# A change to a kernel

A Trainium2 kernel in Tile for eight cores. Each change is traced through the code before it is run; then its result is given, and at the end why.

## The inputs

From the reference program:

~~~python
kernel_name = 'mk_prb_d1_jaxref_r8_fd708a'
_drawn_inputs = setup_float32
def setup_float32(seed: int=0):
    np.random.seed(seed)
    _w = jnp.asarray
    def _L0_attn_setup():
        import jax, jax.numpy as jnp
        import numpy as np
        N_HEADS = 16
        LOCAL_WINDOW = 64
        ROPE_BASE = 10000.0
        def _rotate_half(x):
            x1 = x[..., 0::2]
            x2 = x[..., 1::2]
            return jnp.stack((-x2, x1), axis=-1).reshape(x.shape)
        def _rope_cache(T, hd, dtype):
            half = hd // 2
            inv_freq = 1.0 / ROPE_BASE ** (jnp.arange(half, dtype=dtype) / half)
            t = jnp.arange(T, dtype=dtype)
            freqs = t[:, None] * inv_freq[None, :]
            cos = jnp.repeat(jnp.cos(freqs), 2, axis=-1)
            sin = jnp.repeat(jnp.sin(freqs), 2, axis=-1)
            return (cos, sin)
        key = jax.random.key(0)
        k1, k2, k3, k4 = jax.random.split(key, 4)
        B, T, C = (2, 256, 128)
        x = jax.random.normal(k1, (B, T, C), dtype=jnp.float32)
        Wqkv = jax.random.normal(k2, (3 * C, C), dtype=jnp.float32) * 0.02
        Wproj = jax.random.normal(k3, (C, C), dtype=jnp.float32) * 0.02
        bproj = jax.random.normal(k4, (C,), dtype=jnp.float32) * 0.02
        return {'x': x, 'Wqkv': Wqkv, 'Wproj': Wproj, 'bproj': bproj}
    _L0_attn_in = _L0_attn_setup()
    def _L0_ffn_setup():
        import jax, jax.numpy as jnp
        import numpy as np
        NUM_EXPERTS = 8
        TOP_K = 2
        D = 128
        H = 4 * D
        B, S = (4, 256)
        key = jax.random.key(0)
        ks = jax.random.split(key, 8)
        s = 0.02
        return {'x': jax.random.normal(ks[0], (B, S, D), dtype=jnp.float32), 'gate_w': jax.random.normal(ks[1], (NUM_EXPERTS, D), dtype=jnp.float32) * s, 'gate_b': jnp.zeros((NUM_EXPERTS,), dtype=jnp.float32), 'w1': jax.random.normal(ks[2], (NUM_EXPERTS, D, H), dtype=jnp.float32) * s, 'b1': jnp.zeros((NUM_EXPERTS, H), dtype=jnp.float32), 'w2': jax.random.normal(ks[3], (NUM_EXPERTS, H, D), dtype=jnp.float32) * s, 'b2': jnp.zeros((NUM_EXPERTS, D), dtype=jnp.float32)}
    _L0_ffn_in = _L0_ffn_setup()
    _d = {'L0_attn_x': _L0_attn_in['x'], 'L0_attn_Wqkv': _L0_attn_in['Wqkv'], 'L0_attn_Wproj': _L0_attn_in['Wproj'], 'L0_attn_bproj': _L0_attn_in['bproj'], 'L0_ffn_gate_w': _L0_ffn_in['gate_w'], 'L0_ffn_gate_b': _L0_ffn_in['gate_b'], 'L0_ffn_w1': _L0_ffn_in['w1'], 'L0_ffn_b1': _L0_ffn_in['b1'], 'L0_ffn_w2': _L0_ffn_in['w2'], 'L0_ffn_b2': _L0_ffn_in['b2']}
    _x0 = _d['L0_attn_x']
    _d['L0_attn_x'] = jax.random.normal(jax.random.fold_in(jax.random.key(0), 1), (32, 256, 128), dtype=_x0.dtype)
    del _x0
    return _d
def setup_float32(seed=0):
    import zlib
    import numpy as np
    out = dict(_drawn_inputs(seed))
    spreads = {'L0_ffn_gate_b': (0.0, 0.1), 'L0_ffn_b1': (0.0, 0.48), 'L0_ffn_b2': (0.0, 0.1)}
    factors = {'L0_attn_Wqkv': 6.39, 'L0_attn_Wproj': 6.27, 'L0_attn_bproj': 2.773}
    for name, (base, spread) in spreads.items():
        noise = np.random.default_rng([zlib.crc32(name.encode()), seed]).standard_normal(out[name].shape)
        drawn = base * np.exp(spread * noise) if base else spread * noise
        out[name] = jnp.asarray(drawn.astype(out[name].dtype))
    for name, factor in factors.items():
        out[name] = (out[name] * factor).astype(out[name].dtype)
    return out
def setup_inputs():
    return {k: jnp.asarray(v).astype(jnp.bfloat16) for k, v in setup_float32(0).items()}
~~~

## The kernel

This version passes the check below.

~~~python
import numpy as np
import ml_dtypes
import concourse.bass as bass
from concourse import mybir
F32 = mybir.dt.float32
BF = mybir.dt.bfloat16
U32 = mybir.dt.uint32
ACT = mybir.ActivationFunctionType
OP = mybir.AluOpType
AX = mybir.AxisListType
NB = 4
T = 256
C = 128
TOK = NB * T
E = 8
NEG = -1e30
PE_T = mybir.EngineType.PE
def input_shard_spec():
    return {"L0_attn_x": (("core_a", "core_b", "hbm"), None, None)}
def _constants():
    p = np.arange(128)
    ident = np.eye(128)
    R = np.zeros((128, 128))
    for i in range(64):
        R[2 * i, 2 * i + 1] = -1.0
        R[2 * i + 1, 2 * i] = 1.0
    ca = np.concatenate([ident, R.T], 1).astype(ml_dtypes.bfloat16)
    id32 = (p[:, None] % 32 == np.arange(32)[None, :]).astype(float)
    bdones = (np.arange(32)[None, :] // 8 == (p // 32)[:, None]).astype(float)
    q = np.arange(96)
    k = (p % 32)[:, None]
    pat = np.where((q[None] >= k) & (q[None] <= k + 64), 0.0, NEG)
    cb = np.concatenate([id32, bdones, pat, pat, pat[:, :64], pat[:, :32]], 1).astype(ml_dtypes.bfloat16)
    half = 4
    inv = 1.0 / 10000.0 ** (np.arange(half) / half)
    fr = np.arange(T)[:, None] * inv[None]
    cosT = np.tile(np.repeat(np.cos(fr), 2, -1).T, (16, 1))
    sinT = np.tile(np.repeat(np.sin(fr), 2, -1).T, (16, 1))
    cs = np.concatenate([cosT, sinT], 1).astype(np.float32)
    hm = ((p[:, None] // 8) % 4 == np.arange(4)[None]).astype(float)
    m0 = (p[:, None] != 0).astype(float)
    io = np.tile(np.arange(8.0), 8)[None].repeat(128, 0)
    cf = np.concatenate([hm, m0, 1 - m0, np.full((128, 1), 1e-5), io], 1).astype(np.float32)
    return ca, cb, cs, cf
def kernel(tc, ins, outs):
    nc = tc.nc
    consts = [(nc.inline_tensor(a, n), a) for a, n in zip(_constants(), ("c_a", "c_b", "c_s", "c_f"))]
    zeros = nc.inline_tensor(np.zeros((E, 512), ml_dtypes.bfloat16), "c_z")
    out = outs[0]
    x, wqkv, wproj, bproj = (ins["L0_attn_" + n] for n in ("x", "Wqkv", "Wproj", "bproj"))
    gw, gb, w1, b1, w2, b2 = (ins["L0_ffn_" + n] for n in ("gate_w", "gate_b", "w1", "b1", "w2", "b2"))
    from contextlib import ExitStack
    with ExitStack() as st:
        sb = st.enter_context(tc.sbuf_pool(name="sb", bufs=1))
        wk = st.enter_context(tc.sbuf_pool(name="wk", bufs=3))
        ps = st.enter_context(tc.psum_pool(name="ps", bufs=2))
        nc.scalar.preload_act_table_set("natural_log_exp_and_others")
        ca, cb, cs, cf = (sb.tile(list(a.shape), BF if a.dtype != np.float32 else F32, name=n)
                          for (_, a), n in zip(consts, ("ca", "cb", "cs", "cf")))
        xs = sb.tile([128, NB, 2, C], BF, name="xs")
        wq = sb.tile([128, 3, C], BF, name="wq")
        wp = sb.tile([128, C], BF, name="wp")
        b2p = sb.tile([9, C], BF, name="b2p")
        gws = sb.tile([8, C], BF, name="gws")
        gbs = sb.tile([128, E], BF, name="gbs")
        w1r = sb.tile([128, E, 512], BF, name="w1r")
        w10 = sb.tile([128, E, 512], BF, name="w10")
        w1s = sb.tile([128, E, 512], BF, name="w1s")
        w2s = sb.tile([128, E, 4, C], BF, name="w2s")
        for b in range(2):
            nc.sync.dma_start(xs[:, 2 * b:2 * b + 2], x[2 * b:2 * b + 2].rearrange("b (p i) c -> p b i c", i=2))
        nc.scalar.dma_start(wq[:], wqkv.rearrange("(s o) c -> o s c", s=3))
        nc.scalar.dma_start(ca[:], consts[0][0][:, :])
        nc.sync.dma_start(cf[:], consts[3][0][:, :])
        nc.sync.dma_start(cs[:], consts[2][0][:, :])
        nc.sync.dma_start(cb[:], consts[1][0][:, :])
        nc.gpsimd.dma_start(gws[:], gw[:, :])
        nc.gpsimd.dma_start(gbs[:], gb[:].partition_broadcast(128))
        nc.gpsimd.dma_start(wp[:], wproj[:, :])
        nc.gpsimd.dma_start(b2p[0:8, :], b2[:, :])
        nc.gpsimd.dma_start(b2p[8:9, :], bproj[:].unsqueeze(0))
        nc.sync.dma_start(w1r[1:128], w1.rearrange("e d h -> d e h")[1:128])
        nc.gpsimd.dma_start(w1r[0:1], b1[:, :].unsqueeze(0))
        nc.gpsimd.dma_start(w10[0:1], zeros[:, :].unsqueeze(0))
        nc.sync.dma_start(w10[1:128], w1[:, 0, :].partition_broadcast(127))
        nc.sync.dma_start(w2s[:], w2.rearrange("e (p ch) d -> p e ch d", ch=4))
        ident = ca[:, 0:128]
        id32, bdones, mask = cb[:, 0:32], cb[:, 32:64], cb[:, 64:352]
        def bank(tag="ms", name="msb", shape=(128, 512), dt=F32):
            return ps.tile(list(shape), dt, tag=tag, name=name)
        mm = nc.tensor.matmul
        wqT = sb.tile([128, 2, 2, C], BF, name="wqT")
        hm = sb.tile([128, 4, 128], BF, name="hm")
        wvT = sb.tile([128, 4, C], BF, name="wvT")
        def prep_qk():
            pw = bank()
            for s in range(2):
                mm(pw[:, s * 256:(s + 1) * 256], wq[:, s], ca[:], start=True, stop=True)
            nc.scalar.copy(wqT[:].rearrange("p s r o -> p (s r o)"), pw[:])
        def prep_v():
            for c in range(4):
                nc.vector.tensor_scalar(hm[:, c], ident, cf[:, c:c + 1], None, op0=OP.mult)
            pw = bank()
            mm(pw[:], wq[:, 2], hm[:].rearrange("p c o -> p (c o)"), start=True, stop=True)
            nc.scalar.copy(wvT[:].rearrange("p s o -> p (s o)"), pw[:])
        st6 = sb.tile([128, 8, 6], F32, name="st6")
        mv = sb.tile([128, 8, 2], F32, name="mv")
        rstd = sb.tile([128, 8], F32, name="rstd")
        lv = sb.tile([128, 8], F32, name="lv")
        xn = sb.tile([128, 8, C], BF, name="xn")
        xnT = sb.tile([128, NB, 128, 2], BF, name="xnT")
        x1T = sb.tile([128, NB, 128, 2], BF, name="x1T")
        xnTf = xnT[:].rearrange("c b p i -> c (b p i)")
        x1Tf = x1T[:].rearrange("c b p i -> c (b p i)")
        qT = sb.tile([128, TOK], BF, name="qT")
        kT = sb.tile([128, TOK], BF, name="kT")
        km = sb.tile([128, 4, TOK], BF, name="km")
        vbd = sb.tile([128, 32, C], BF, name="vbd")
        w9 = sb.tile([128, 8, 9], F32, name="w9")
        w9T = sb.tile([9, 8, 128], BF, name="w9T")
        wpT = sb.tile([128, C], BF, name="wpT")
        gwT = sb.tile([128, E], BF, name="gwT")
        yT = sb.tile([128, TOK], BF, name="yT")
        acc = sb.tile([128, 8, C], F32, name="acc")
        def norm(b):
            for i in range(2):
                t = 2 * b + i
                nc.vector.bn_stats(st6[:, t], xs[:, b, i])
                nc.vector.bn_aggr(mv[:, t], st6[:, t:t + 1])
            tt = slice(2 * b, 2 * b + 2)
            nc.scalar.activation(lv[:, tt], mv[:, tt, 1], ACT.Ln, bias=cf[:, 6:7])
            nc.scalar.activation(rstd[:, tt], lv[:, tt], ACT.Exp, scale=-0.5)
            for i in range(2):
                t = 2 * b + i
                nc.vector.tensor_scalar(xn[:, t], xs[:, b, i], mv[:, t, 0:1], rstd[:, t:t + 1],
                                        op0=OP.subtract, op1=OP.mult)
        def transp(b):
            pt = bank("ms", "pt", (128, 2, 128), BF)
            for i in range(2):
                nc.tensor.transpose(pt[:, i], xn[:, 2 * b + i], ident)
            nc.vector.tensor_copy(xnT[:, b].rearrange("c p i -> c i p"), pt[:])
        def qk(b):
            sl = slice(b * T, b * T + T)
            for s, dst in ((1, kT), (0, qT)):
                p0 = bank("ms", "p0", (128, 2, 256))
                for r in range(2):
                    mm(p0[:, r], wqT[:, s, r], xnTf[:, sl], start=True, stop=True)
                t0 = wk.tile([128, 2, 256], BF, name="t0")
                nc.vector.tensor_tensor(t0[:], p0[:], cs[:].rearrange("p (r t) -> p r t", r=2), op=OP.mult)
                if s == 1:
                    nc.vector.tensor_tensor(dst[:, sl], t0[:, 0], t0[:, 1], op=OP.add)
                    for c in range(4):
                        eng = nc.vector if c < 2 else nc.gpsimd
                        eng.tensor_scalar(km[:, c, sl], kT[:, sl], cf[:, c:c + 1], None, op0=OP.mult)
                else:
                    nc.gpsimd.tensor_tensor(dst[:, sl], t0[:, 0], t0[:, 1], op=OP.add)
        def ones_row(b):
            sl = slice(b * T, b * T + T)
            nc.gpsimd.tensor_scalar(x1Tf[:, sl], xnTf[:, sl], cf[:, 4:5], cf[:, 5:6], op0=OP.mult, op1=OP.add)
        def sub_w1(es):
            for e in es:
                nc.gpsimd.tensor_tensor(w1s[:, e], w1r[:, e], w10[:, e], op=OP.subtract)
        def values(b):
            for j in range(2):
                pv = bank("ms", "pv")
                for kk in range(4):
                    kb = 8 * b + 4 * j + kk
                    for c in range(4):
                        mm(pv[32 * c:32 * c + 32, 128 * kk:128 * kk + 128], xnTf[:, 32 * kb:32 * kb + 32], wvT[:, c],
                           start=True, stop=True, skip_group_check=True)
                kb = 8 * b + 4 * j
                nc.scalar.copy(vbd[:, kb:kb + 4].rearrange("p k o -> p (k o)"), pv[:])
        def gates():
            pw = bank()
            mm(pw[:, 0:128], wp[:], ident, start=True, stop=True)
            mm(pw[:, 128:136], gws[:], ca[0:8, 0:8], start=True, stop=True)
            nc.vector.tensor_copy(wpT[:], pw[:, 0:128])
            nc.vector.tensor_copy(gwT[:], pw[:, 128:136])
            g8 = sb.tile([128, 8, E], F32, name="g8")
            pg = bank()
            for t in range(8):
                mm(pg[:, 8 * t:8 * t + 8], xnT[:, t // 2, :, t % 2], gwT[:], start=True, stop=True)
            nc.vector.tensor_tensor(g8[:], pg[:, 0:64].rearrange("p (t e) -> p t e", e=E),
                                    gbs[:].unsqueeze(1).to_broadcast([128, 8, E]), op=OP.add)
            m8 = sb.tile([128, 8, 8], F32, name="m8")
            i8 = sb.tile([128, 8, 8], U32, name="i8")
            for t in range(8):
                nc.vector.max(m8[:, t], g8[:, t])
                nc.vector.max_index(i8[:, t], m8[:, t], g8[:, t])
            i2 = sb.tile([128, 2, 8], F32, name="i2")
            dd = sb.tile([128, 8], F32, name="dd")
            ww = sb.tile([128, 2, 8], F32, name="ww")
            ed = sb.tile([128, 8], F32, name="ed")
            den2 = sb.tile([128, 8], F32, name="den2")
            nc.vector.tensor_tensor(dd[:], m8[:, :, 1], m8[:, :, 0], op=OP.subtract)
            nc.scalar.activation(ed[:], dd[:], ACT.Exp)
            nc.vector.tensor_copy(i2[:], i8[:, :, 0:2].rearrange("p t k -> p k t"))
            nc.vector.tensor_scalar(den2[:], ed[:], 1.0, None, op0=OP.add)
            nc.vector.reciprocal(ww[:, 0], den2[:])
            nc.vector.tensor_tensor(ww[:, 1], ww[:, 0], ed[:], op=OP.mult)
            io8 = cf[:, 7:71].rearrange("p (t e) -> p t e", e=8)
            eq = [sb.tile([128, 8, E], F32, name=f"eq{k}") for k in range(2)]
            for k in range(2):
                nc.vector.tensor_tensor(eq[k][:], io8, i2[:, k].unsqueeze(2).to_broadcast([128, 8, E]), op=OP.is_equal)
                nc.gpsimd.tensor_tensor(eq[k][:], eq[k][:], ww[:, k].unsqueeze(2).to_broadcast([128, 8, E]), op=OP.mult)
            nc.gpsimd.memset(w9[:, :, 8:9], 1.0)
            nc.gpsimd.tensor_tensor(w9[:, :, 0:8], eq[0][:], eq[1][:], op=OP.add)
            w9b = sb.tile([128, 8, 9], BF, name="w9b")
            nc.gpsimd.tensor_copy(w9b[:], w9[:])
            pwt = bank("ms", "pwt", (128, 8, 128), BF)
            for t in range(8):
                nc.tensor.transpose(pwt[0:9, t], w9b[:, t], ident)
            nc.vector.tensor_copy(w9T[:], pwt[0:9])
        scale = float(1.0 / np.sqrt(8.0))
        nosync = mybir.DependencyInfo(mybir.DependencyClass.NoSync, mybir.DependencyReason.DATA)
        def geom(hf):
            wd = [min(96, T - 32 * (4 * hf + kk)) for kk in range(4)]
            return wd, [sum(wd[:kk]) for kk in range(4)], sum(wd)
        def scores(b, hf):
            wd, of, W = geom(hf)
            P = wk.tile([128, 4, 384], BF, name="P")
            for gp in range(2):
                sc = bank("sc", "sc", (128, 2, 512))
                for c in range(4):
                    cr = slice(32 * c, 32 * c + 32)
                    for gl in range(2):
                        gr = slice(32 * (2 * gp + gl), 32 * (2 * gp + gl) + 32)
                        if hf == 0:
                            mm(sc[cr, gl, 0:W].rearrange("p (a w) -> p a w", a=4), id32[gr],
                               mask[gr, 0:96].unsqueeze(1).to_broadcast([32, 4, 96]), start=True, stop=False, skip_group_check=True)
                        else:
                            mm(sc[cr, gl, 0:W], id32[gr], mask[gr], start=True, stop=False, skip_group_check=True)
                for kk in range(4):
                    t0 = b * T + 32 * (4 * hf + kk)
                    for c in range(4):
                        cr = slice(32 * c, 32 * c + 32)
                        for gl in range(2):
                            gr = slice(32 * (2 * gp + gl), 32 * (2 * gp + gl) + 32)
                            mm(sc[cr, gl, of[kk]:of[kk] + wd[kk]], km[gr, c, t0:t0 + 32], qT[gr, t0:t0 + wd[kk]],
                               start=False, stop=(kk == 3), skip_group_check=True)
                nc.scalar.activation(P[:, 2 * gp:2 * gp + 2, 0:W], sc[:, :, 0:W], ACT.Exp, scale=scale)
            return P
        def attend(b, hf, P, av):
            wd, of, W = geom(hf)
            for kk in range(4):
                kb = 4 * hf + kk
                num = []
                for nd in range(2):
                    for g in range(4):
                        gr = slice(32 * g, 32 * g + 32)
                        rhs = P[:, g, of[kk]:of[kk] + wd[kk]]
                        o = av[gr, 256 * nd + 32 * kb:256 * nd + 32 * kb + wd[kk]]
                        if nd == 0:
                            num.append(mm(o, vbd[:, b * 8 + kb, gr], rhs, start=(kb == 0), stop=(kb == 7), skip_group_check=True))
                        else:
                            d = mm(o, bdones, rhs, start=False, stop=(kb == 7), skip_group_check=True)
                            if kb == 0:
                                tc.add_manual_dep(d.ins, num[g].ins.name, nosync, reason="bank bits")
        def finish_attention(b, av):
            ld = wk.tile([128, T], F32, name="ld")
            rd = wk.tile([128, T], F32, name="rd")
            nc.scalar.activation(ld[:], av[:, 256:512], ACT.Ln)
            nc.scalar.activation(rd[:], ld[:], ACT.Exp, scale=-1.0)
            nc.vector.tensor_tensor(yT[:, b * T:(b + 1) * T], av[:, 0:256], rd[:], op=OP.mult)
        def base(b):
            pb = bank("ms", "pb", (128, 2, 128))
            yv = yT[:, b * T:(b + 1) * T].rearrange("h (p i) -> h p i", i=2)
            for i in range(2):
                mm(pb[:, i], yv[:, :, i], wpT[:], start=True, stop=False)
                mm(pb[:, i], w9T[:, 2 * b + i], b2p[:], start=False, stop=True)
            nc.vector.tensor_tensor(acc[:, 2 * b:2 * b + 2], pb[:], acc[:, 2 * b:2 * b + 2], op=OP.add)
        st.enter_context(tc.manual_schedule(engines={mybir.EngineType.Pool, mybir.EngineType.PE}))
        av2 = ps.tile([128, 2, 512], F32, tag="av", name="av2", bufs=1)
        Ps = {}
        def S(b, hf):
            Ps[b, hf] = scores(b, hf)
        def A(b, hf):
            attend(b, hf, Ps[b, hf], av2[:, b % 2])
            if hf == 1:
                finish_attention(b, av2[:, b % 2])
        norm(0)
        prep_qk()
        transp(0)
        norm(1)
        qk(0)
        prep_v()
        transp(1)
        values(0)
        S(0, 0)
        qk(1)
        norm(2)
        S(0, 1)
        A(0, 0)
        values(1)
        transp(2)
        S(1, 0)
        A(0, 1)
        qk(2)
        norm(3)
        S(1, 1)
        A(1, 0)
        values(2)
        transp(3)
        S(2, 0)
        A(1, 1)
        qk(3)
        S(2, 1)
        ones_row(0)
        sub_w1(range(0, 2))
        A(2, 0)
        values(3)
        S(3, 0)
        A(2, 1)
        gates()
        sub_w1(range(2, 4))
        S(3, 1)
        A(3, 0)
        A(3, 1)
        sub_w1(range(4, 8))
        for b in range(1, 4):
            ones_row(b)
        ob = sb.tile([128, NB, 2, C], BF, name="ob")
        ev = sb.tile([128, NB, 8, 256], BF, name="ev")
        todo = [(b, e) for b in range(NB) for e in range(E)]
        hss = {}
        def up(n):
            b, e = todo[n]
            ph = ps.tile([128, 4, 256], F32, tag="av" if n % 3 == 2 else "sc", name="ph", bufs=1 if n % 3 == 2 else 2)
            for ch in range(4):
                mm(ph[:, ch], w1s[:, e, ch::4], x1Tf[:, b * T:b * T + T], start=True, stop=True)
            hss[n] = wk.tile([128, 4, 256], BF, name="hs", bufs=4)
            nc.scalar.activation(hss[n][:], ph[:], ACT.Gelu)
        def down(n):
            b, e = todo[n]
            hv = hss[n][:].rearrange("h ch (p i) -> h ch p i", i=2)
            pd = bank("ms", "pd", (128, 2, 128))
            for i in range(2):
                for ch in range(4):
                    mm(pd[:, i], hv[:, ch, :, i], w2s[:, e, ch], start=(ch == 0), stop=(ch == 3))
            for i in range(2):
                t = 2 * b + i
                src = xs[:, b, i] if e == 0 else acc[:, t]
                dst = ob[:, b, i] if e == E - 1 else acc[:, t]
                nc.vector.scalar_tensor_tensor(dst, pd[:, i], w9[:, t, e:e + 1], src, op0=OP.mult, op1=OP.add)
        with tc.collective(replica_groups=[list(range(8))], shared_outs=[ev[:]], sems=NB) as cc:
            up(0)
            up(1)
            for n, (b, e) in enumerate(todo):
                if n + 2 < len(todo):
                    up(n + 2)
                down(n)
                if e == 4:
                    base(b)
                if e == E - 1:
                    cc.remote_dma_broadcast_einops(ev[:, b], ob[:, b].rearrange("p i c -> p (i c)"), remote_sem=cc.sems[b], repeat="R p f -> S p R f")
            for b in range(NB):
                cc.wait_inc(cc.sems[b], 16, acquire=[ev[:, b]])
                nc.sync.dma_start(out.rearrange("(r b) (p i) c -> b p r (i c)", b=NB, i=2)[b], ev[:, b])
~~~

## The check

Each version is built for the chip and then run in the instruction-level simulator with its race detector on. The run must end, and the outputs must be finite and agree with the reference within bounds. A version can fail by a data race, a semaphore race, a deadlock, NaN or inf, wrong values, a read of memory that it has not written, or a refusal by the build. The simulator fills memory that was never written with NaN and refuses most reads of bytes that still belong to an earlier tile. Tile gives a tile its slot at its first write; tiles of one tag take their slots in the order in which the code first writes them, while other ready work may be reordered; a deadlock over slots is found when the kernel is built.

## Change 1, to the kernel above

~~~diff
--- before.py
+++ after.py
@@ -25,7 +25,7 @@
         R[2 * i, 2 * i + 1] = -1.0
         R[2 * i + 1, 2 * i] = 1.0
     ca = np.concatenate([ident, R.T], 1).astype(ml_dtypes.bfloat16)
-    id32 = (p[:, None] % 32 == np.arange(32)[None, :]).astype(float)
+    id32 = (p[:, None] % 32 == np.arange(128)[None, :] % 32).astype(float)
     bdones = (np.arange(32)[None, :] // 8 == (p // 32)[:, None]).astype(float)
     q = np.arange(96)
     k = (p % 32)[:, None]
@@ -85,7 +85,7 @@
         nc.sync.dma_start(w10[1:128], w1[:, 0, :].partition_broadcast(127))
         nc.sync.dma_start(w2s[:], w2.rearrange("e (p ch) d -> p e ch d", ch=4))
         ident = ca[:, 0:128]
-        id32, bdones, mask = cb[:, 0:32], cb[:, 32:64], cb[:, 64:352]
+        id32, bdones, mask = cb[:, 0:128], cb[:, 128:160], cb[:, 160:448]
         def bank(tag="ms", name="msb", shape=(128, 512), dt=F32):
             return ps.tile(list(shape), dt, tag=tag, name=name)
         mm = nc.tensor.matmul
@@ -114,7 +114,7 @@
         x1Tf = x1T[:].rearrange("c b p i -> c (b p i)")
         qT = sb.tile([128, TOK], BF, name="qT")
         kT = sb.tile([128, TOK], BF, name="kT")
-        km = sb.tile([128, 4, TOK], BF, name="km")
+        km = sb.tile([128, 32, 4, 32], BF, name="km")
         vbd = sb.tile([128, 32, C], BF, name="vbd")
         w9 = sb.tile([128, 8, 9], F32, name="w9")
         w9T = sb.tile([9, 8, 128], BF, name="w9T")
@@ -151,7 +151,7 @@
                     nc.vector.tensor_tensor(dst[:, sl], t0[:, 0], t0[:, 1], op=OP.add)
                     for c in range(4):
                         eng = nc.vector if c < 2 else nc.gpsimd
-                        eng.tensor_scalar(km[:, c, sl], kT[:, sl], cf[:, c:c + 1], None, op0=OP.mult)
+                        eng.tensor_scalar(km[:, 8 * b:8 * b + 8, c], kT[:, sl].rearrange("p (k j) -> p k j", j=32), cf[:, c:c + 1], None, op0=OP.mult)
                 else:
                     nc.gpsimd.tensor_tensor(dst[:, sl], t0[:, 0], t0[:, 1], op=OP.add)
         def ones_row(b):
@@ -169,7 +169,7 @@
                         mm(pv[32 * c:32 * c + 32, 128 * kk:128 * kk + 128], xnTf[:, 32 * kb:32 * kb + 32], wvT[:, c],
                            start=True, stop=True, skip_group_check=True)
                 kb = 8 * b + 4 * j
-                nc.scalar.copy(vbd[:, kb:kb + 4].rearrange("p k o -> p (k o)"), pv[:])
+                (nc.scalar.copy if j == 0 else nc.vector.tensor_copy)(vbd[:, kb:kb + 4].rearrange("p k o -> p (k o)"), pv[:])
         def gates():
             pw = bank()
             mm(pw[:, 0:128], wp[:], ident, start=True, stop=True)
@@ -221,23 +221,20 @@
             P = wk.tile([128, 4, 384], BF, name="P")
             for gp in range(2):
                 sc = bank("sc", "sc", (128, 2, 512))
-                for c in range(4):
-                    cr = slice(32 * c, 32 * c + 32)
+                for gl in range(2):
+                    gr = slice(32 * (2 * gp + gl), 32 * (2 * gp + gl) + 32)
+                    i4 = id32[gr]
+                    if hf == 0:
+                        mm(sc[:, gl, 0:W].rearrange("p (a w) -> p a w", a=4), i4,
+                           mask[gr, 0:96].unsqueeze(1).to_broadcast([32, 4, 96]), start=True, stop=False, skip_group_check=True)
+                    else:
+                        mm(sc[:, gl, 0:W], i4, mask[gr], start=True, stop=False, skip_group_check=True)
+                for kk in range(4):
+                    t0 = b * T + 32 * (4 * hf + kk)
                     for gl in range(2):
                         gr = slice(32 * (2 * gp + gl), 32 * (2 * gp + gl) + 32)
-                        if hf == 0:
-                            mm(sc[cr, gl, 0:W].rearrange("p (a w) -> p a w", a=4), id32[gr],
-                               mask[gr, 0:96].unsqueeze(1).to_broadcast([32, 4, 96]), start=True, stop=False, skip_group_check=True)
-                        else:
-                            mm(sc[cr, gl, 0:W], id32[gr], mask[gr], start=True, stop=False, skip_group_check=True)
-                for kk in range(4):
-                    t0 = b * T + 32 * (4 * hf + kk)
-                    for c in range(4):
-                        cr = slice(32 * c, 32 * c + 32)
-                        for gl in range(2):
-                            gr = slice(32 * (2 * gp + gl), 32 * (2 * gp + gl) + 32)
-                            mm(sc[cr, gl, of[kk]:of[kk] + wd[kk]], km[gr, c, t0:t0 + 32], qT[gr, t0:t0 + wd[kk]],
-                               start=False, stop=(kk == 3), skip_group_check=True)
+                        mm(sc[:, gl, of[kk]:of[kk] + wd[kk]], km[gr, t0 // 32].rearrange("p c j -> p (c j)"), qT[gr, t0:t0 + wd[kk]],
+                           start=False, stop=(kk == 3), skip_group_check=True)
                 nc.scalar.activation(P[:, 2 * gp:2 * gp + 2, 0:W], sc[:, :, 0:W], ACT.Exp, scale=scale)
             return P
         def attend(b, hf, P, av):
~~~

### Trace

1. The diff, hunk by hunk.
- `_constants`: `id32` grows from [128, 32] to [128, 128], so `cb` grows by 96 columns.
- Views of `cb`: `id32` 0:128, `bdones` 128:160, `mask` 160:448.
- `km`: from `[128, 4, TOK]` to `[128, 32, 4, 32]`, BF, pool `sb`.
- `qk`: the four writes of `km` on Vector and Pool take a 3-D output and a rearranged `kT` input.
- `values`: the evacuation for j = 1 moves from ScalarE to VectorE.
- `scores`: the loop over `c` goes; each matmul writes 128 partitions of `sc` (tag `sc`, two banks a tile) with a 128-column stationary operand.

2. Widths of `cb`. `pat` is [128, 96], because q has 96 entries and k is [128, 1]. The concatenation has 128 + 32 + 96 + 96 + 64 + 32 = 448 columns. The views end at 128, 160 and 448, so `mask` has 288 columns as before. The tile takes its shape from `a.shape`, and `nc.sync.dma_start(cb[:], consts[1][0][:, :])` fills all of it. In numpy, `p[:, None] % 32 == np.arange(128)[None, :] % 32` binds `%` before `==`, giving a boolean [128, 128]. `bdones` keeps its 32 columns. Space grows by 192 bytes a partition; `km` stays at 4096 elements. No new space question arises.

3. Which element of `km` holds which key? Old: `km[:, c, t]`. New: for b = 0, `km[:, 0:8, c]` is [128, 8, 32] with steps 128 and 1; the input `kT[:, sl].rearrange("p (k j) -> p k j", j=32)` is [128, 8, 32]. So `km[p, 8b+k, c, j]` = `kT[p, 256b+32k+j]` times the head mask c. For b = 3 the slice is 24:32, the end of the tile. The reader takes `km[gr, t0 // 32]` with t0 = 256b + 32(4hf + kk): b = 0, hf = 0, kk = 0 gives 0; b = 2, hf = 1, kk = 1 gives 672 // 32 = 21 = 16 + 5; b = 3, hf = 1, kk = 3 gives 31. Block and batch agree.

4. Is the flattened stationary operand legal? `km[gr, k]` is [32, 4, 32] with steps 32 and 1, contiguous, so `"p c j -> p (c j)"` gives 128 unit-step columns. Column 32c + j is head c, key j. The output partition is therefore 32c + j, the quadrant that the old `cr` named. The layout of `sc` is unchanged, as are `P`, `bdones` and `attend`.

5. Do the mask matmuls put the right mask at each partition? The old `id32[gr]` was a 32 by 32 identity written to each `cr`. The new one has 1 at (r, m) where m % 32 == r, so output partition m receives `mask[32g + m % 32]`. `pat` depends on p % 32 alone, so each quadrant gets the same mask as before. Contraction is over 32 partitions for both operands, at the same start partition, 0, 32, 64 or 96.

6. Matmul shapes. For hf = 0, `wd` is [96, 96, 96, 96], W = 384, output [128, 4, 96]; the moving operand is the mask broadcast [32, 4, 96], equal in count. For hf = 1, `wd` is [96, 96, 64, 32] and W = 288 = mask width. Offsets are 0, 96, 192, 256. The float32 output takes 1536 or 1152 bytes, and each `gl` owns a bank of 512 floats, so no matmul crosses a bank. The moving `qT[gr, t0:t0+wd]` ends at 256(b+1) at most.

7. Accumulation bits. The first matmul in bank `gl` is the mask with `start=True`. By the Trainium skill's PSUM page, it clears the bits over the bank and the quadrants written, now all four, and sets those of its columns. The kk matmuls then add at disjoint column ranges within 0:W. Formerly each quadrant had its own start; now one start covers all four. Every bit read is set by that start. No second start occurs in the bank before the Exp read. `stop=(kk == 3)` falls on a subrange, with `skip_group_check=True` retained.

8. Can two row tiles write one PSUM bank together? The skill warns that different row tiles must not access the same bank at once. `gl` selects both the row group, 32(2gp + gl), and the bank `sc[:, gl]`. Bank 0 of a tile sees only row group 2gp, bank 1 only 2gp + 1. The next gp takes another tile of tag `sc`. On slot reuse, the previous user is released after the ScalarE read, so matmuls of another row group wait for it. In the FFN phase, `ph` matmuls with K = 128 reuse the slots after the same kind of release. The warning is met by the index `gl` itself.

9. Is the four-row-group interleaving broken with stationary loads? Each `mm` names its own stationary operand, and PE is a manually scheduled queue. The Trainium skill says matmuls start and complete in program order. Within one bank all writers are on that queue in that order. Nothing remains here.

10. Do the writes of `km` precede the reads? c = 0, 1 run on Vector, c = 2, 3 on Pool, each after the `kT` add. One matmul now reads all four heads' blocks, so it depends on two engines. Tile tracks accesses to the tile and emits the waits. In program order `qk(0)` precedes `S(0, 0)`, `qk(1)` precedes `S(1, 0)`, `qk(2)` precedes `S(2, 0)` and `qk(3)` precedes `S(3, 0)`. The interleaved layout puts Vector and Pool writes in adjacent 64-byte runs, but at disjoint bytes. A coarse overlap test could add an ordering between them in program order, which makes no cycle, since Pool already waits on `kT` from Vector and Vector's c = 0, 1 come earlier in the code.

11. Operand legality on Pool: input and output are SBUF bf16, `cf[:, c:c+1]` is a float32 scalar as before, and a 3-D pattern is ordinary. No PSUM is touched.

12. The evacuation. `nc.vector.tensor_copy` reads float32 PSUM [128, 512], one bank, and writes bf16 SBUF `vbd[:, kb:kb+4]` flattened to 512. PSUM reads by VectorE are legal. For b = 3, j = 1, kb = 28, ending at 32. Could this make a slot deadlock with `ms`, bufs 2? `pv` is released by the copy, which waits only on the PE matmuls of `values(b)`. Those wait on `xnT` and `wvT`, both written from code earlier in the order. Vector is not manually ordered, but any earlier Vector work, such as `t0` in `qk`, depends on PE work issued before. No backward edge appears.

13. Removed work: only the inner `c` loops go, with no explicit waits. The numerical sums are the same: in a given output partition the contraction runs over the same 32 rows, so exact zeros from other heads still mask.

14. Weighing. The riskiest new access is the 128-partition write into `sc[:, gl]` by row-tiled matmuls; it closes because `gl` ties one row group to one bank. The layout change is carried on both sides by `km[:, 8 * b:8 * b + 8, c]` and `km[gr, t0 // 32]`. No fault was found, and the forecast is a pass.

Verdict before the run: it passes the check (chance of passing: 92 in 100).

### Result

The version passed the check.

## Why change 1 passed

A near version was refused by the build:

~~~text
AssertionError: matmul: the stationary operand (lhsT) lowers to [[352, 32], [0, 4], [1, 32]], which must be a [K, M] pattern with exactly one free dimension (got 3 dims including the partition dim); slice or rearrange lhsT so its free dims merge (the compiler back end: "RHS AP can only have one free dimension")
~~~

From that version to this one:

~~~diff
--- before.py
+++ after.py
@@ -26,5 +26,5 @@
         R[2 * i + 1, 2 * i] = 1.0
     ca = np.concatenate([ident, R.T], 1).astype(ml_dtypes.bfloat16)
-    id32 = (p[:, None] % 32 == np.arange(32)[None, :]).astype(float)
+    id32 = (p[:, None] % 32 == np.arange(128)[None, :] % 32).astype(float)
     bdones = (np.arange(32)[None, :] // 8 == (p // 32)[:, None]).astype(float)
     q = np.arange(96)
@@ -86,5 +86,5 @@
         nc.sync.dma_start(w2s[:], w2.rearrange("e (p ch) d -> p e ch d", ch=4))
         ident = ca[:, 0:128]
-        id32, bdones, mask = cb[:, 0:32], cb[:, 32:64], cb[:, 64:352]
+        id32, bdones, mask = cb[:, 0:128], cb[:, 128:160], cb[:, 160:448]
         def bank(tag="ms", name="msb", shape=(128, 512), dt=F32):
             return ps.tile(list(shape), dt, tag=tag, name=name)
@@ -115,5 +115,5 @@
         qT = sb.tile([128, TOK], BF, name="qT")
         kT = sb.tile([128, TOK], BF, name="kT")
-        km = sb.tile([128, 4, TOK], BF, name="km")
+        km = sb.tile([128, 32, 4, 32], BF, name="km")
         vbd = sb.tile([128, 32, C], BF, name="vbd")
         w9 = sb.tile([128, 8, 9], F32, name="w9")
@@ -152,5 +152,5 @@
                     for c in range(4):
                         eng = nc.vector if c < 2 else nc.gpsimd
-                        eng.tensor_scalar(km[:, c, sl], kT[:, sl], cf[:, c:c + 1], None, op0=OP.mult)
+                        eng.tensor_scalar(km[:, 8 * b:8 * b + 8, c], kT[:, sl].rearrange("p (k j) -> p k j", j=32), cf[:, c:c + 1], None, op0=OP.mult)
                 else:
                     nc.gpsimd.tensor_tensor(dst[:, sl], t0[:, 0], t0[:, 1], op=OP.add)
@@ -224,5 +224,5 @@
                 for gl in range(2):
                     gr = slice(32 * (2 * gp + gl), 32 * (2 * gp + gl) + 32)
-                    i4 = id32[gr].unsqueeze(1).to_broadcast([32, 4, 32])
+                    i4 = id32[gr]
                     if hf == 0:
                         mm(sc[:, gl, 0:W].rearrange("p (a w) -> p a w", a=4), i4,
@@ -234,5 +234,5 @@
                     for gl in range(2):
                         gr = slice(32 * (2 * gp + gl), 32 * (2 * gp + gl) + 32)
-                        mm(sc[:, gl, of[kk]:of[kk] + wd[kk]], km[gr, :, t0:t0 + 32], qT[gr, t0:t0 + wd[kk]],
+                        mm(sc[:, gl, of[kk]:of[kk] + wd[kk]], km[gr, t0 // 32].rearrange("p c j -> p (c j)"), qT[gr, t0:t0 + wd[kk]],
                            start=False, stop=(kk == 3), skip_group_check=True)
                 nc.scalar.activation(P[:, 2 * gp:2 * gp + 2, 0:W], sc[:, :, 0:W], ACT.Exp, scale=scale)
~~~

For each key block and row group the change replaces four 32-column stationary operands by one of 128 columns. The place where that could most easily break is the shape of this operand: the builder takes a stationary operand with exactly one free dimension, a rule that comes from the message.

The near version read `id32[gr].unsqueeze(1).to_broadcast([32, 4, 32])` from a 32-column `id32`. With the older `cb` row of 352 columns this lowers to [[352, 32], [0, 4], [1, 32]], the pattern in the message: a step of 0 cannot merge with a step of 1. Its other operand, `km[gr, :, t0:t0 + 32]` from `[128, 4, TOK]`, has steps 1024 and 1, which do not merge either; the build stopped at the mask matmul first, so that refusal was not run.

Here `np.arange(128)[None, :] % 32` stores the identity four times, so `id32[gr]` is 128 unit-step columns. `km = sb.tile([128, 32, 4, 32], BF, name="km")` puts the four heads of a block side by side, steps 32 and 1, and `km[gr, t0 // 32].rearrange("p c j -> p (c j)")` merges. The write `km[:, 8 * b:8 * b + 8, c]` matches that layout, and `gl` keeps one row group per bank.

The trace in hindsight. The forecast was right. Step 4 decided it: it tested the flattened `km` operand for unit-step columns; step 5 covered the values of `id32` and its contraction, while its single free dimension follows from the slice `id32[gr]`, found in step 2's views. The recounts hold: `cb` 448 columns, growth 192 bytes, `km` blocks 0, 21 and 31, W 384 and 288, output 1536 or 1152 bytes. Step 12 is loose: "any earlier Vector work, such as `t0` in `qk`, depends on PE work issued before" fails for `bn_stats` in `norm`, which reads `xs` from a DMA; no deadlock follows. The result settles the doubts of steps 10 and 12 for the build and simulator. Step 8 rests on the index `gl` in the code, since the check as described does not name collisions of row tiles. There was no run on a chip.

To carry over. When several narrow matmuls are fused into one with a wider stationary operand, compute the steps of that operand's free dimensions and check that they merge into one, then check that the writer uses the new layout.
